# Fused cross-attention and MoE kernel: DVE ordering on the weighted-pair buffer, hand-combined mean and variance, an earlier logit-scaling step, and ordering of the reciprocal lengths

A Trainium2 kernel in raw Bass, reviewed for correctness before it was run.

## The reference

~~~python
import numpy as np
import jax
import jax.numpy as jnp
def _softmax(x, axis=-1):
    return jax.nn.softmax(x, axis=axis)
def _gelu(x):
    return jax.nn.gelu(x, approximate=True)
def _silu(x):
    return jax.nn.silu(x)
def _sigmoid(x):
    return jax.nn.sigmoid(x)
def _layernorm(x, axis=-1, eps=1e-05):
    m = jnp.mean(x, axis=axis, keepdims=True)
    v = jnp.var(x, axis=axis, keepdims=True)
    return (x - m) / jnp.sqrt(v + eps)
def _scatter_add(tgt, idx, src, axis=0):
    return tgt.at[idx].add(src)
def _segment_sum(src, seg, n):
    return jax.ops.segment_sum(src, seg, n)
kernel_name = 'mk_xattn_ffn_d1_seqx_r4_182020'
def setup_inputs(seed: int=0):
    np.random.seed(seed)
    _w = jnp.asarray
    def _rec_inputs():
        import jax
        import jax.numpy as jnp
        _rk = jax.random.key(seed)
        x = 0.0003765 + 1 * jax.random.normal(jax.random.fold_in(_rk, 1), (16, 256, 512), jnp.float32)
        _lenS = 256 - jax.random.randint(jax.random.fold_in(_rk, 7), (16,), 0, max(1, 256 // 4) + 1, jnp.int32)
        _lenS2 = 256 - jax.random.randint(jax.random.fold_in(_rk, 8), (16,), 0, max(1, 256 // 4) + 1, jnp.int32)
        _ctx_2048P = jax.random.normal(jax.random.fold_in(_rk, 11), (16, 16, 512), jnp.float32)
        _ctx_2048c = jax.random.dirichlet(jax.random.fold_in(_rk, 511), 0.3 * jnp.ones((16,), jnp.float32), (16, 256))
        _ctx_2048t = jnp.einsum('bsk,bkd->bsd', _ctx_2048c, _ctx_2048P)
        _ctx_2048t = _ctx_2048t * jax.lax.rsqrt(jnp.mean(jnp.square(_ctx_2048t)) + 1e-12) * 0.953939
        ctx_2048 = -0.000292821 + 1.00034 * (_ctx_2048t + 0.3 * jax.random.normal(jax.random.fold_in(_rk, 611), (16, 256, 512), jnp.float32))
        return (x, ctx_2048)
    x, ctx_2048 = _rec_inputs()
    def _L0_xattn_setup():
        import jax, jax.numpy as jnp
        import numpy as np
        key = jax.random.key(seed)
        k1, k2, k3, k4, k5 = jax.random.split(key, 5)
        B, D_MODEL, L = (2, 256, 512)
        HEAD_DIM = 8
        H = D_MODEL // HEAD_DIM
        return {'k': jax.random.normal(k1, (B, D_MODEL, L), dtype=jnp.float32), 'v': jax.random.normal(k2, (B, D_MODEL, L), dtype=jnp.float32), 'q': jax.random.normal(k3, (B, D_MODEL, L), dtype=jnp.float32), 'ssm_kernel': jax.random.normal(k4, (H, L), dtype=jnp.float32), 'D': jax.random.normal(k5, (H,), dtype=jnp.float32), 'head_dim': HEAD_DIM}
    _L0_xattn_all = _L0_xattn_setup()
    _L0_xattn_in = {k: v for k, v in _L0_xattn_all.items() if k in ('ssm_kernel', 'D')}
    del _L0_xattn_all
    def _L0_ffn_setup():
        import jax, jax.numpy as jnp
        import numpy as np
        IN_F, OUT_F = (512, 512)
        N_EXPERTS, RANK, TOP_K = (8, 128, 2)
        key = jax.random.key(seed)
        k_x, k_r, k_a, k_b = jax.random.split(key, 4)
        hidden_states = jax.random.normal(k_x, (4, 1024, IN_F), dtype=jnp.float32)
        router_w = jax.random.normal(k_r, (IN_F, N_EXPERTS), dtype=jnp.float32) * IN_F ** (-0.5)
        Wa = jax.random.normal(k_a, (N_EXPERTS, IN_F, RANK), dtype=jnp.float32) * IN_F ** (-0.5)
        Wb = jax.random.normal(k_b, (N_EXPERTS, RANK, OUT_F), dtype=jnp.float32) * RANK ** (-0.5)
        return {'hidden_states': hidden_states, 'router_w': router_w, 'Wa': Wa, 'Wb': Wb}
    _L0_ffn_all = _L0_ffn_setup()
    _L0_ffn_in = {k: v for k, v in _L0_ffn_all.items() if k in ('router_w', 'Wa', 'Wb')}
    del _L0_ffn_all
    return {'x': x, 'ctx_2048': ctx_2048, 'L0_xattn_ssm_kernel': _L0_xattn_in['ssm_kernel'], 'L0_xattn_D': _L0_xattn_in['D'], 'L0_ffn_router_w': _L0_ffn_in['router_w'], 'L0_ffn_Wa': _L0_ffn_in['Wa'], 'L0_ffn_Wb': _L0_ffn_in['Wb']}
def reference(x, ctx_2048, L0_xattn_ssm_kernel, L0_xattn_D, L0_ffn_router_w, L0_ffn_Wa, L0_ffn_Wb):
    import jax
    import jax.numpy as jnp
    def _L0_xattn_ref(k, v, q, ssm_kernel, D, head_dim):
        import jax, jax.numpy as jnp
        import numpy as np
        B, HD, L = k.shape
        H = HD // head_dim
        fft_size = 2 * L
        k_ = k.reshape(B, H, head_dim, L)
        v_ = v.reshape(B, H, head_dim, L)
        q_ = q.reshape(B, H, head_dim, L)
        kv = jnp.einsum('bhil,bhjl->bijhl', k_, v_)
        kv_f = jnp.fft.rfft(kv, n=fft_size)
        kernel_f = jnp.fft.rfft(ssm_kernel, n=fft_size)
        y = jnp.fft.irfft(kv_f * kernel_f, n=fft_size)[..., :L]
        out = y + kv * D[None, None, None, :, None]
        out = jnp.einsum('bijhl,bhil->bjhl', out, q_)
        out = jnp.transpose(out, (0, 2, 1, 3)).reshape(B, H * head_dim, L)
        return out.astype(k.dtype)
    def _L0_ffn_ref(hidden_states, router_w, Wa, Wb):
        import jax, jax.numpy as jnp
        import numpy as np
        IN_F, OUT_F = (512, 512)
        N_EXPERTS, RANK, TOP_K = (8, 128, 2)
        B, S, D = hidden_states.shape
        x = hidden_states.reshape(-1, D)
        norm = jnp.maximum(jnp.linalg.norm(x, axis=-1, keepdims=True), 1e-12)
        router_logits = x / norm @ router_w
        routing_weights = jax.nn.softmax(router_logits.astype(jnp.float32), axis=-1)
        rw, selected_experts = jax.lax.top_k(routing_weights, TOP_K)
        rw = rw / jnp.sum(rw, axis=-1, keepdims=True)
        rw = rw.astype(hidden_states.dtype)
        combine = jnp.sum(jax.nn.one_hot(selected_experts, N_EXPERTS, dtype=rw.dtype) * rw[..., None], axis=1)
        out = jnp.zeros((x.shape[0], OUT_F), dtype=hidden_states.dtype)
        for e in range(N_EXPERTS):
            out = out + combine[:, e, None] * (x @ Wa[e] @ Wb[e])
        return out.reshape(B, S, OUT_F)
    x = x + _L0_xattn_ref(ctx_2048, ctx_2048, _layernorm(x, axis=-1), L0_xattn_ssm_kernel, L0_xattn_D, 8)
    x = x + _L0_ffn_ref(_layernorm(x, axis=-1), L0_ffn_router_w, L0_ffn_Wa, L0_ffn_Wb)
    return x
_drawn_inputs = setup_inputs
def setup_inputs(seed=0):
    import zlib
    import numpy as np
    out = dict(_drawn_inputs(seed))
    spreads = {}
    factors = {'L0_ffn_router_w': 5.157, 'L0_ffn_Wa': 4.433, 'L0_ffn_Wb': 4.433}
    for name, (base, spread) in spreads.items():
        noise = np.random.default_rng([zlib.crc32(name.encode()), seed]).standard_normal(out[name].shape)
        drawn = base * np.exp(spread * noise) if base else spread * noise
        out[name] = jnp.asarray(drawn.astype(out[name].dtype))
    for name, factor in factors.items():
        out[name] = (out[name] * factor).astype(out[name].dtype)
    return out
~~~

## The kernel before

This version failed with a data race:

~~~text
RaceCondition: Single-core race (core 0)
WRITE(w) without proper synchronization with prior op READ(w) which is DVE instruction #39, but this WRITE is only synchronized with DVE instructions through #38.
Prior Instruction I-2407 : DVE TensorTensor wait:S[sum_steps]>=8 out=[dt.float32@att_set+24:[[512, 128], [64, 8], [1, 40]]] in=[dt.float32@w_set+248:[[2304, 128], [288, 8], [1, 40]], dt.float32@w_set+128:[[2304, 128], [288, 8], [1, 40]]] op=AluOpType.add  update:S[sum_steps]++1
Current Instruction I-2412 : DVE TensorTensor wait:S[q_sums]>=8 out=[dt.float32@w_set:[[2304, 128], [1, 288]]] in=[dt.float32@y00_set:[[512, 128], [1, 288]], dt.float32@qs_set+2496:[[4992, 128], [1, 288]]] op=AluOpType.mult 
~~~

~~~python
from contextlib import ExitStack
import concourse.bass as bass
from concourse import mybir
F32 = mybir.dt.float32
F32R = mybir.dt.float32r
ALU = mybir.AluOpType
ACT = mybir.ActivationFunctionType
AX_X = mybir.AxisListType.X
P = 128
B = 16
HD = 8
H = 32
L = 512
NB = L // P
HALF = 2
BH = B // HALF
CH = HD * BH
REC = 36 * BH
D4 = 3 * CH
D0 = D4 + CH // 2
QREC = REC + 3 * BH
CREC = CH + 3 * BH
NREC = NB * HALF
G = 4
NG = H // G
T = G * P
E = 8
RANK = 128
EPS = 1e-5
HUGE = 3.0e38
USES = E + G
PAD = P + L
STEPS = [[], [("T", 0)], [("T", 1)], [("T", 2)],
         [("T", 3), ("L", 0)], [("R", 0)], [("S", 0)], [("S", 1), ("S", 2)],
         [("S", 3)], [("S", 4)], [("S", 5)], [("S", 6), ("S", 7)],
         [("O", 0)], [("O", 1)], [("O", 2)], [("O", 3)]]
def head(g, s):
    return g * G + s
def loads(g, s, ring):
    return g * (G // ring) + s // ring + 1
def before(g, s, n):
    return isinstance(g, int) and head(g, s) < n
SUMS = 10
ROUTE = 17
def build(nc, x_t, c_t, taps, skip, w_r, w_a, w_b, consts, select, out_t):
    padded = nc.dram_tensor("padded_taps", [H, PAD], F32, kind="Internal").ap()
    with ExitStack() as ctx:
        def sb(name, shape, dt=F32):
            return ctx.enter_context(nc.sbuf_tensor(name, shape, dt))
        def sem(name):
            return ctx.enter_context(nc.semaphore(name))
        def bank(name):
            return ctx.enter_context(nc.psum_tensor(name, [P, 512], F32))
        cst = sb("cst", [P, P + E])
        ident, preference = cst[:, 0:P], cst[:, P:P + E]
        sel_f = sb("sel_f", [40, E, P])
        sel = sb("sel", [40, E, P], F32R)
        minus_half = sb("minus_half", [P, G])
        wa = sb("wa", [P, NB, E, RANK])
        wb = sb("wb", [P, E, L])
        wr = sb("wr", [P, NB, E])
        kp = sb("kp", [H, PAD])
        skips = sb("skips", [H, 1])
        x_in = sb("x_in", [P, G, L])
        c_in = sb("c_in", [P, 2, NREC, CREC])
        toep = sb("toep", [P, 2, L])
        csum4 = sb("csum4", [P, NREC, CH // 2])
        csum2 = sb("csum2", [P, NREC, CH // 4])
        csum1 = sb("csum1", [P, NREC, BH])
        csum = sb("csum", [P, NREC, BH])
        cdiff = sb("cdiff", [P, NREC, CH])
        pair = sb("pair", [P, 2, NREC, REC])
        qn = sb("qn", [P, L])
        qs = sb("qs", [P, 2, NREC, QREC])
        w = sb("w", [P, NREC, REC])
        u = sb("u", [P, NREC, CH])
        att = sb("att", [P, NREC, CH])
        stat1 = sb("stat1", [P, 6])
        mv1 = sb("mv1", [P, 2, 2])
        ve1 = sb("ve1", [P, 2])
        rstd1 = sb("rstd1", [P, 2])
        x2 = sb("x2", [P, G, L])
        stat2 = sb("stat2", [P, 6])
        mv2 = sb("mv2", [P, G, 2])
        ve2 = sb("ve2", [P, G])
        rstd2 = sb("rstd2", [P, G])
        nn = sb("nn", [P, G])
        nn2 = sb("nn2", [P, G])
        rlen = sb("rlen", [P, G])
        xn = sb("xn", [P, 2, L])
        xn_t = sb("xn_t", [P, NB, T])
        res = sb("res", [P, G, L])
        lg = sb("lg", [P, 6, G, E])
        red = sb("red", [P, 6, G])
        ex = sb("ex", [P, G, E])
        comb = sb("comb", [P, G, E])
        comb_t = sb("comb_t", [40, T], F32R)
        cw = sb("cw", [P, 2, T])
        hs = sb("hs", [P, E, T])
        y_ps = [[bank(f"y{i}{f}") for f in range(HALF)] for i in range(2)]
        t_ps = bank("t_ps")
        m_ps = bank("m_ps")
        e_ps = [bank("e0"), bank("e1")]
        s_const, s_w, s_taps = sem("const_loaded"), sem("weights_loaded"), sem("taps_loaded")
        s_pad0, s_padd, s_padw = sem("pad_zeroed"), sem("skip_added"), sem("padded_written")
        s_x = [sem(f"x_loaded{i}") for i in range(G)]
        s_c = [sem(f"c_loaded{i}") for i in range(2)]
        s_t = [sem(f"toep_loaded{i}") for i in range(2)]
        s_sel, s_selr, s_half = sem("comb_rows_zeroed"), sem("select_rounded"), sem("minus_half_ready")
        s_bn, s_mv1, s_ve1, s_rstd1 = sem("stats1"), sem("meanvar1"), sem("var_eps1"), sem("rstd1_ready")
        s_cs, s_csum, s_cd, s_pair = sem("channel_sum_steps"), sem("channel_sum"), sem("channel_diff"), sem("pairs_ready")
        s_qn, s_qT, s_qev, s_qs = sem("q_normed"), sem("q_transposed"), sem("q_evacuated"), sem("q_sums")
        s_y, s_wt = sem("conv_done"), sem("weighted")
        s_sum, s_att = sem("sum_steps"), sem("att_transposed")
        s_x2, s_bn2, s_mv2, s_ve2 = sem("x2_ready"), sem("stats2"), sem("meanvar2"), sem("var_eps2")
        s_rs2, s_nn0, s_nn, s_rl = sem("rstd2_ready"), sem("length_part"), sem("squared_length"), sem("rlength_ready")
        s_res, s_xn, s_xT, s_xev = sem("residual_kept"), sem("xn_ready"), sem("xn_transposed"), sem("xn_evacuated")
        s_lg, s_rt, s_ex = sem("logits"), sem("routing_steps"), sem("exp_done")
        s_cT, s_cH, s_cL = sem("combine_transposed"), sem("combine_high"), sem("combine_low")
        s_cb, s_cc = sem("combine_spread"), sem("combine_copied")
        s_e, s_eu = sem("expert_done"), sem("expert_used")
        s_out = [sem(f"stored{i}") for i in range(G)]
        block = ctx.enter_context(nc.Block())
        def run(eng, group):
            group(0, convs=True, experts=False, last=False)
            group(1, convs=True, experts=True, last=False)
            with eng.Fori(2, NG - 1) as g:
                group(g, convs=True, experts=True, last=False)
            group(NG - 1, convs=True, experts=True, last=True)
            group(NG, convs=False, experts=True, last=True)
        @block.sync
        def _(sp):
            def load_x(g, s):
                if not before(g, s, G):
                    sp.wait_ge(s_x2, head(g, s - G) + 1)
                sp.dma_start(x_in[:, s % G, :], x_t[head(g, s)]).then_inc(s_x[s % G], 16)
            def load_c(g, s):
                if not before(g, s, 2):
                    sp.wait_ge(s_pair, 2 * (head(g, s) - 1))
                sp.dma_start(c_in[:, s % 2], c_t[head(g, s)].rearrange("p (n c) -> p n c", n=NREC))\
                    .then_inc(s_c[s % 2], 16)
            def load_toeplitz(g, s):
                if not before(g, s, 2):
                    sp.wait_ge(s_y, NB * (head(g, s) - 1))
                sp.dma_start(toep[:, s % 2, :], bass.AP(padded.tensor, head(g, s) * PAD + 1, [[1, P], [1, L]]))\
                    .then_inc(s_t[s % 2], 16)
            load_x(0, 0)
            sp.dma_start(cst[:], consts).then_inc(s_const, 16)
            load_c(0, 0)
            sp.wait_ge(s_pad0, 1)
            sp.dma_start(kp[:, P:PAD], taps).then_inc(s_taps, 16)
            sp.dma_start(skips[:], skip).then_inc(s_taps, 16)
            load_x(0, 1)
            load_c(0, 1)
            sp.wait_ge(s_padd, 1)
            sp.dma_start(padded, kp[:]).then_inc(s_padw, 16)
            load_x(0, 2)
            sp.wait_ge(s_padw, 16)
            load_toeplitz(0, 0)
            sp.dma_start(sel_f[:], select).then_inc(s_w, 16)
            for n in range(NB):
                sp.dma_start(wa[:, n], w_a[:, n * P:(n + 1) * P, :].rearrange("e p n -> p e n")).then_inc(s_w, 16)
            sp.dma_start(wb[:], w_b.rearrange("e p n -> p e n")).then_inc(s_w, 16)
            sp.dma_start(wr[:], w_r.rearrange("(c p) e -> p c e", p=P)).then_inc(s_w, 16)
            def group(g, convs, experts, last):
                for s in range(G):
                    if convs and not (last and s + 1 >= G):
                        load_toeplitz(g, s + 1)
                    if convs and not (last and s + 2 >= G):
                        load_c(g, s + 2)
                    if convs and not (last and s + 3 >= G):
                        load_x(g, s + 3)
                if experts:
                    for i in range(G):
                        sp.wait_ge(s_eu, USES * (g - 1) + E + i + 1)
                        sp.dma_start(out_t[head(g - 1, i)], res[:, i, :]).then_inc(s_out[i], 16)
            run(sp, group)
            for i in range(G):
                sp.wait_ge(s_out[i], 16 * NG)
        @block.gpsimd
        def _(pool):
            def power(out, base, done):
                nc.gpsimd.tensor_tensor(out, base, minus_half[:, 0:1], ALU.pow).then_inc(done, 1)
            def prep(g, s):
                h = head(g, s)
                pool.wait_ge(s_c[s % 2], 16 * loads(g, s, 2))
                if not before(g, s, 1):
                    pool.wait_ge(s_cd, h)
                c = c_in[:, s % 2]
                nc.gpsimd.tensor_tensor(csum4[:], c[:, :, 0:32], c[:, :, 32:64], ALU.add).then_inc(s_cs, 1)
                pool.wait_ge(s_cs, 3 * h + 1)
                nc.gpsimd.tensor_tensor(csum2[:], csum4[:, :, 0:16], csum4[:, :, 16:32], ALU.add).then_inc(s_cs, 1)
                pool.wait_ge(s_cs, 3 * h + 2)
                nc.gpsimd.tensor_tensor(csum1[:], csum2[:, :, 0:8], csum2[:, :, 8:16], ALU.add).then_inc(s_cs, 1)
                pool.wait_ge(s_cs, 3 * h + 3)
                nc.gpsimd.tensor_scalar(csum[:], csum1[:], 0.5, None, ALU.mult).then_inc(s_csum, 1)
                pool.wait_ge(s_ve1, h + 1)
                power(rstd1[:, s % 2:s % 2 + 1], ve1[:, s % 2:s % 2 + 1], s_rstd1)
            def q_sums(g, s):
                pool.wait_ge(s_qev, 2 * head(g, s) + 2)
                q = qs[:, s % 2]
                for d in (1, 2, 3):
                    nc.gpsimd.tensor_tensor(q[:, :, (d - 1) * CH:d * CH], q[:, :, D0:D0 + CH],
                                            q[:, :, D0 + d * BH:D0 + d * BH + CH], ALU.add).then_inc(s_qs, 1)
                nc.gpsimd.tensor_tensor(q[:, :, D4:D0], q[:, :, D0:D0 + 32], q[:, :, D0 + 32:D0 + 64], ALU.add)\
                    .then_inc(s_qs, 1)
            def lengths(g, s):
                h, i = head(g, s), s % G
                pool.wait_ge(s_ve2, h + 1)
                power(rstd2[:, i:i + 1], ve2[:, i:i + 1], s_rs2)
                pool.wait_ge(s_nn, h + 1)
                power(rlen[:, i:i + 1], nn2[:, i:i + 1], s_rl)
            nc.gpsimd.memset(minus_half[:], -0.5).then_inc(s_half, 1)
            nc.gpsimd.memset(comb_t[:].bitcast(F32), 0.0).then_inc(s_sel, 1)
            pool.wait_ge(s_half, 1)
            prep(0, 0)
            q_sums(0, 0)
            def group(g, convs, experts, last):
                for s in range(G):
                    if convs and not (last and s == G - 1):
                        prep(g, s + 1)
                    if (convs or s == 0) and not before(g, s, 1):
                        lengths(g, s - 1)
                    if convs and not (last and s == G - 1):
                        q_sums(g, s + 1)
            run(pool, group)
        @block.scalar
        def _(act):
            def q_out(g, s):
                h = head(g, s)
                act.wait_ge(s_qT, h + 1)
                if not before(g, s, 2):
                    act.wait_ge(s_wt, NB * (h - 1))
                src = t_ps[:].rearrange("p (n c) -> p n c", n=NREC)
                nc.scalar.copy(qs[:, s % 2, :, D0:D0 + CH], src).then_inc(s_qev, 1)
                nc.scalar.copy(qs[:, s % 2, :, REC:QREC], src[:, :, 0:3 * BH]).then_inc(s_qev, 1)
            def keep(g, i):
                act.wait_ge(s_x2, head(g - 1, i) + 1)
                if not before(g, 0, 2 * G):
                    act.wait_ge(s_out[i], 16 * (g - 1))
                nc.scalar.copy(res[:, i, :], x2[:, i, :]).then_inc(s_res, 1)
            def xn_out(g, i):
                act.wait_ge(s_xT, head(g - 1, i) + 1)
                nc.scalar.copy(xn_t[:, :, i * P:(i + 1) * P], m_ps[:].rearrange("p (c t) -> p c t", c=NB))\
                    .then_inc(s_xev, 1)
            def route(g):
                act.wait_ge(s_rt, ROUTE * (g - 1) + 3)
                nc.scalar.activation(ex[:], lg[:, 1], ACT.Exp).then_inc(s_ex, 1)
                act.wait_ge(s_cT, g)
                if before(g, 0, 2 * G):
                    act.wait_ge(s_sel, 1)
                nc.scalar.copy(comb_t[0:E, :], m_ps[0:E, :]).then_inc(s_cH, 1)
            def spread(g, e):
                act.wait_ge(s_cb, E * (g - 1) + e + 1)
                if e >= 2:
                    act.wait_ge(s_eu, USES * (g - 1) + e - 1)
                nc.scalar.copy(cw[:, e % 2, :], m_ps[:]).then_inc(s_cc, 1)
            def group(g, convs, experts, last):
                for s in range(G):
                    for r in range(NB):
                        if r == 2 and convs and not (last and s == G - 1):
                            q_out(g, s + 1)
                        for what, n in STEPS[s * NB + r] if experts else ():
                            if what == "T":
                                keep(g, n)
                                xn_out(g, n)
                            if what == "R":
                                route(g)
                            if what == "S":
                                spread(g, n)
            q_out(0, 0)
            run(act, group)
        @block.tensor
        def _(pe):
            def transpose_blocks(out, block_of, done):
                for n in range(NB):
                    turned = pe.matmul(out[:, n * P:(n + 1) * P], block_of(n), ident, start=(n == 0),
                                       stop=(n == NB - 1), is_transpose=True, skip_group_check=True)
                turned.then_inc(done, 1)
            def turn_q(g, s):
                h = head(g, s)
                pe.wait_ge(s_qn, h + 1)
                if not before(g, s, 2):
                    pe.wait_ge(s_x2, h - 1)
                transpose_blocks(t_ps, lambda n: qn[:, n * P:(n + 1) * P], s_qT)
            def convolve(g, s, r):
                h = head(g, s)
                if r == 0:
                    pe.wait_ge(s_t[s % 2], 16 * loads(g, s, 2))
                    pe.wait_ge(s_pair, 2 * (h + 1))
                if not (before(g, s, 1) and r < 2):
                    pe.wait_ge(s_wt, NB * h + r - 1)
                for f in range(HALF):
                    for n in range(r + 1):
                        product = pe.matmul(y_ps[r % 2][f][:, 0:REC], toep[:, s % 2, (r - n) * P:(r - n + 1) * P],
                                            pair[:, s % 2, n * HALF + f, :], start=(n == 0), stop=(n == r))
                product.then_inc(s_y, 1)
            def turn_attention(g, s):
                h = head(g, s)
                pe.wait_ge(s_sum, SUMS * (h + 1))
                pe.wait_ge(s_qev, 2 * min(h + 2, H) if isinstance(g, int) else 2 * (h + 2))
                transpose_blocks(t_ps, lambda n: att[:, n * HALF:(n + 1) * HALF, :], s_att)
            def turn_x(g, i):
                pe.wait_ge(s_xn, head(g - 1, i) + 1)
                if i > 0:
                    pe.wait_ge(s_xev, head(g - 1, i))
                elif not before(g, 0, 2 * G):
                    pe.wait_ge(s_cc, E * (g - 1))
                transpose_blocks(m_ps, lambda n: xn[:, i % 2, n * P:(n + 1) * P], s_xT)
            def logits(g):
                pe.wait_ge(s_xev, G * g)
                if before(g, 0, 2 * G):
                    pe.wait_ge(s_w, 16 * (NB + 3))
                for i in range(G):
                    for n in range(NB):
                        product = pe.matmul(m_ps[:, i * E:(i + 1) * E], xn_t[:, n, i * P:(i + 1) * P], wr[:, n, :],
                                            start=(i == 0 and n == 0), stop=(n == NB - 1), skip_group_check=True)
                product.then_inc(s_lg, 1)
            def turn_combine(g):
                pe.wait_ge(s_rt, ROUTE * g)
                for i in range(G):
                    turned = pe.matmul(m_ps[0:E, i * P:(i + 1) * P], comb[:, i, :], ident, start=(i == 0),
                                       stop=(i == G - 1), is_transpose=True, skip_group_check=True)
                turned.then_inc(s_cT, 1)
            def expert_bank(g, n):
                if n >= 2 or not before(g, 0, 2 * G):
                    pe.wait_ge(s_eu, USES * (g - 1) + n - 1)
            def hidden(g, e):
                if e == 0:
                    pe.wait_ge(s_cL, g)
                    if before(g, 0, 2 * G):
                        pe.wait_ge(s_selr, 1)
                else:
                    pe.wait_ge(s_cc, E * (g - 1) + e)
                pe.matmul(m_ps[:], sel[:, e, :], comb_t[:], start=True, stop=True).then_inc(s_cb, 1)
                expert_bank(g, e)
                for n in range(NB):
                    product = pe.matmul(e_ps[e % 2][:], wa[:, n, e, :], xn_t[:, n, :], start=(n == 0), stop=(n == NB - 1))
                product.then_inc(s_e, 1)
            def outputs(g, i):
                expert_bank(g, E + i)
                if i == 0:
                    pe.wait_ge(s_eu, USES * (g - 1) + E)
                for e in range(E):
                    product = pe.matmul(e_ps[i % 2][:], hs[:, e, i * P:(i + 1) * P], wb[:, e, :],
                                        start=(e == 0), stop=(e == E - 1))
                product.then_inc(s_e, 1)
            def group(g, convs, experts, last):
                for s in range(G):
                    for r in range(NB):
                        if convs:
                            convolve(g, s, r)
                        if r == 0 and (convs or s == 0) and not before(g, s, 1):
                            turn_attention(g, s - 1)
                        if r == 2 and convs and not (last and s == G - 1):
                            turn_q(g, s + 1)
                        for what, n in STEPS[s * NB + r] if experts else ():
                            if what == "T":
                                turn_x(g, n)
                            if what == "L":
                                logits(g)
                            if what == "R":
                                turn_combine(g)
                            if what == "S":
                                hidden(g, n)
                            if what == "O":
                                outputs(g, n)
            pe.wait_ge(s_const, 16)
            turn_q(0, 0)
            run(pe, group)
        @block.vector
        def _(dve):
            def moments(g, s):
                h, k = head(g, s), s % 2
                dve.wait_ge(s_x[s % G], 16 * loads(g, s, G))
                nc.vector.bn_stats(stat1[:], x_in[:, s % G, :]).then_inc(s_bn, 1)
                dve.wait_ge(s_bn, h + 1)
                nc.vector.bn_aggr(mv1[:, k, :], stat1[:]).then_inc(s_mv1, 1)
                dve.wait_ge(s_mv1, h + 1)
                nc.vector.tensor_scalar(ve1[:, k:k + 1], mv1[:, k, 1:2], EPS, None, ALU.add).then_inc(s_ve1, 1)
            def norm_q(g, s):
                h, k = head(g, s), s % 2
                dve.wait_ge(s_rstd1, h + 1)
                if not before(g, s, 1):
                    dve.wait_ge(s_qT, h)
                nc.vector.tensor_scalar(qn[:], x_in[:, s % G, :], mv1[:, k, 0:1], rstd1[:, k:k + 1],
                                        ALU.subtract, ALU.mult).then_inc(s_qn, 1)
            def pairs(g, s):
                h, k = head(g, s), s % 2
                c = c_in[:, k]
                dve.wait_ge(s_csum, h + 1)
                if not before(g, s, 1):
                    dve.wait_ge(s_pair, 2 * h)
                nc.vector.tensor_tensor(
                    cdiff[:].rearrange("p n (k b) -> p n k b", b=BH), c[:, :, 0:CH].rearrange("p n (k b) -> p n k b", b=BH),
                    csum[:].unsqueeze(2).to_broadcast([P, NREC, HD, BH]), ALU.subtract).then_inc(s_cd, 1)
                if not before(g, s, 2):
                    dve.wait_ge(s_y, NB * (h - 1))
                for d in (1, 2, 3):
                    nc.vector.tensor_tensor(pair[:, k, :, (d - 1) * CH:d * CH], c[:, :, 0:CH],
                                            c[:, :, d * BH:d * BH + CH], ALU.mult)
                nc.vector.tensor_tensor(pair[:, k, :, D4:D0], c[:, :, 0:32], c[:, :, 32:64], ALU.mult).then_inc(s_pair, 1)
                dve.wait_ge(s_cd, h + 1)
                nc.vector.scalar_tensor_tensor(pair[:, k, :, D0:REC], cdiff[:], 2.0, c[:, :, 0:CH], ALU.mult, ALU.mult).then_inc(s_pair, 1)
            def weigh(g, s, r):
                h = head(g, s)
                dve.wait_ge(s_y, NB * h + r + 1)
                if r == 0:
                    dve.wait_ge(s_qs, NB * (h + 1))
                for f in range(HALF):
                    n = r * HALF + f
                    weighted = nc.vector.tensor_tensor(w[:, n, :], y_ps[r % 2][f][:, 0:REC], qs[:, s % 2, n, 0:REC], ALU.mult)
                weighted.then_inc(s_wt, 1)
            def sum_pairs(g, s):
                h = head(g, s)
                a = w[:, :, D0:REC]
                a2 = a.rearrange("p n (t c) -> p n t c", t=2)
                first = SUMS * h
                def add(out, in0, in1, after):
                    if after:
                        dve.wait_ge(s_sum, first + after)
                    nc.vector.tensor_tensor(out, in0, in1, ALU.add).then_inc(s_sum, 1)
                dve.wait_ge(s_wt, NB * (h + 1))
                add(a, a, w[:, :, 0:CH], 0)
                add(u[:], w[:, :, CH:2 * CH], w[:, :, 2 * CH:D4], 0)
                add(a2, a2, w[:, :, D4:D0].unsqueeze(2).to_broadcast([P, NREC, 2, CH // 2]), 1)
                add(a, a, u[:], 3)
                for d in (1, 2, 3):
                    k, lo, after = d * BH, (d - 1) * CH, 2 * d + 2
                    out = a
                    if d == 3:
                        out = att[:]
                        if not before(g, s, 1):
                            dve.wait_ge(s_att, h)
                    add(out[:, :, k:CH], a[:, :, k:CH], w[:, :, lo:lo + CH - k], after)
                    add(out[:, :, 0:k], a[:, :, 0:k], w[:, :, lo + CH - k:lo + CH], after)
            def residual(g, s):
                h, i = head(g, s), s % G
                dve.wait_ge(s_att, h + 1)
                if not before(g, s, G):
                    dve.wait_ge(s_res, h - G + 1)
                nc.vector.tensor_tensor(x2[:, i, :], t_ps[:], x_in[:, i, :], ALU.add).then_inc(s_x2, 1)
                dve.wait_ge(s_x2, h + 1)
                nc.vector.bn_stats(stat2[:], x2[:, i, :]).then_inc(s_bn2, 1)
                dve.wait_ge(s_bn2, h + 1)
                nc.vector.bn_aggr(mv2[:, i, :], stat2[:]).then_inc(s_mv2, 1)
                dve.wait_ge(s_mv2, h + 1)
                nc.vector.tensor_scalar(ve2[:, i:i + 1], mv2[:, i, 1:2], EPS, None, ALU.add).then_inc(s_ve2, 1)
                dve.wait_ge(s_rs2, h + 1)
                nc.vector.scalar_tensor_tensor(nn[:, i:i + 1], rstd2[:, i:i + 1], rstd2[:, i:i + 1], mv2[:, i, 1:2],
                                               ALU.mult, ALU.mult).then_inc(s_nn0, 1)
                dve.wait_ge(s_nn0, h + 1)
                nc.vector.tensor_scalar(nn2[:, i:i + 1], nn[:, i:i + 1], float(L), 1e-24, ALU.mult, ALU.max).then_inc(s_nn, 1)
            def norm_x(g, i):
                n = head(g - 1, i)
                dve.wait_ge(s_rs2, n + 1)
                if i >= 2 or not before(g, 0, 2 * G):
                    dve.wait_ge(s_xT, n - 1)
                nc.vector.tensor_scalar(xn[:, i % 2, :], x2[:, i, :], mv2[:, i, 0:1], rstd2[:, i:i + 1],
                                        ALU.subtract, ALU.mult).then_inc(s_xn, 1)
            def route(g):
                first = ROUTE * (g - 1)
                done = [0]
                wide = lambda a: a.unsqueeze(2).to_broadcast([P, G, E])
                lower = preference.unsqueeze(1).to_broadcast([P, G, E])
                def step(ins):
                    done[0] += 1
                    ins.then_inc(s_rt, 1)
                    dve.wait_ge(s_rt, first + done[0])
                dve.wait_ge(s_lg, g)
                dve.wait_ge(s_rl, G * g)
                step(nc.vector.tensor_tensor(lg[:, 0], m_ps[:, 0:G * E].rearrange("p (i e) -> p i e", i=G), wide(rlen[:]), ALU.mult))
                step(nc.vector.tensor_reduce(red[:, 0], lg[:, 0], AX_X, ALU.max))
                step(nc.vector.tensor_tensor(lg[:, 1], lg[:, 0], wide(red[:, 0]), ALU.subtract))
                step(nc.vector.scalar_tensor_tensor(lg[:, 2], lg[:, 1], 0.0, lower, ALU.is_ge, ALU.mult))
                step(nc.vector.tensor_reduce(red[:, 1], lg[:, 2], AX_X, ALU.max))
                step(nc.vector.tensor_tensor(lg[:, 3], lg[:, 2], wide(red[:, 1]), ALU.is_equal))
                step(nc.vector.scalar_tensor_tensor(lg[:, 4], lg[:, 3], -HUGE, lg[:, 1], ALU.mult, ALU.add))
                step(nc.vector.tensor_reduce(red[:, 2], lg[:, 4], AX_X, ALU.max))
                step(nc.vector.tensor_tensor(lg[:, 5], lg[:, 4], wide(red[:, 2]), ALU.is_equal))
                step(nc.vector.tensor_tensor(lg[:, 2], lg[:, 5], lower, ALU.mult))
                step(nc.vector.tensor_reduce(red[:, 3], lg[:, 2], AX_X, ALU.max))
                step(nc.vector.tensor_tensor(lg[:, 4], lg[:, 2], wide(red[:, 3]), ALU.is_equal))
                step(nc.vector.tensor_tensor(lg[:, 0], lg[:, 3], lg[:, 4], ALU.add))
                dve.wait_ge(s_ex, g)
                step(nc.vector.tensor_tensor(lg[:, 5], ex[:], lg[:, 0], ALU.mult))
                step(nc.vector.reduce_sum(red[:, 4], lg[:, 5], AX_X))
                step(nc.vector.reciprocal(red[:, 5], red[:, 4]))
                step(nc.vector.tensor_tensor(comb[:], lg[:, 5], wide(red[:, 5]), ALU.mult))
                dve.wait_ge(s_cH, g)
                nc.vector.tensor_tensor(comb_t[32:32 + E, :], m_ps[0:E, :], comb_t[0:E, :].bitcast(F32), ALU.subtract)\
                    .then_inc(s_cL, 1)
            def weigh_hidden(g, e):
                dve.wait_ge(s_e, USES * (g - 1) + e + 1)
                dve.wait_ge(s_cc, E * (g - 1) + e + 1)
                nc.vector.tensor_tensor(hs[:, e, :], e_ps[e % 2][:], cw[:, e % 2, :], ALU.mult).then_inc(s_eu, 1)
            def finish(g, i):
                dve.wait_ge(s_e, USES * (g - 1) + E + i + 1)
                dve.wait_ge(s_res, head(g - 1, i) + 1)
                nc.vector.tensor_tensor(res[:, i, :], e_ps[i % 2][:], res[:, i, :], ALU.add).then_inc(s_eu, 1)
            nc.vector.memset(kp[:, 0:P], 0.0).then_inc(s_pad0, 1)
            moments(0, 0)
            dve.wait_ge(s_taps, 32)
            nc.vector.tensor_tensor(kp[:, P:P + 1], kp[:, P:P + 1], skips[:], ALU.add).then_inc(s_padd, 1)
            norm_q(0, 0)
            pairs(0, 0)
            def group(g, convs, experts, last):
                for s in range(G):
                    more = convs and not (last and s == G - 1)
                    for r in range(NB):
                        if convs:
                            weigh(g, s, r)
                        if r == 0 and more:
                            moments(g, s + 1)
                        if r == 1 and (convs or s == 0) and not before(g, s, 1):
                            residual(g, s - 1)
                        if r == 1 and more:
                            norm_q(g, s + 1)
                        if r == 2 and more:
                            pairs(g, s + 1)
                        if r == NB - 1 and convs:
                            sum_pairs(g, s)
                        if experts and s == 0:
                            norm_x(g, r)
                        if before(g, 0, 1) and s == 1 and r == 0:
                            dve.wait_ge(s_w, 16 * (NB + 3))
                            nc.vector.tensor_copy(sel[:], sel_f[:]).then_inc(s_selr, 1)
                        for what, n in STEPS[s * NB + r] if experts else ():
                            if what == "R":
                                route(g)
                            if what == "S":
                                weigh_hidden(g, n)
                            if what == "O":
                                finish(g, n)
            run(dve, group)
def kernel(x, ctx_2048, L0_xattn_ssm_kernel, L0_xattn_D, L0_ffn_router_w, L0_ffn_Wa, L0_ffn_Wb):
    import numpy as np
    import concourse.bacc as bacc
    from concourse.bass_utils import run_bass_kernel_spmd
    x_t = np.asarray(x).reshape(HALF, BH, H, HD, L).transpose(2, 0, 3, 1, 4).reshape(H, P, L)
    c = np.asarray(ctx_2048).reshape(HALF, BH, H, HD, NB, P)[..., ::-1].transpose(2, 5, 4, 0, 3, 1)
    c_t = np.concatenate([c, c[:, :, :, :, 0:3]], axis=4).reshape(H, P, NREC * CREC)
    consts = np.concatenate([np.eye(P, dtype=np.float32),
                             np.tile(np.arange(E, 0, -1, dtype=np.float32), (P, 1))], axis=1)
    select = np.zeros((40, E, P), np.float32)
    for e in range(E):
        select[e, e] = select[32 + e, e] = 1.0
    ins = {"x_t": x_t, "c_t": c_t, "taps": np.asarray(L0_xattn_ssm_kernel), "skip": np.asarray(L0_xattn_D).reshape(H, 1),
           "w_r": np.asarray(L0_ffn_router_w), "w_a": np.asarray(L0_ffn_Wa), "w_b": np.asarray(L0_ffn_Wb),
           "consts": consts, "select": select}
    nc = bacc.Bacc("TRN2", target_bir_lowering=False, num_devices=1)
    arrays, args = {}, []
    for name, a in ins.items():
        a = np.ascontiguousarray(a)
        arrays[f"in_{name}_dram"] = a
        args.append(nc.dram_tensor(f"in_{name}_dram", a.shape, mybir.dt.from_np(a.dtype), kind="ExternalInput").ap())
    args.append(nc.dram_tensor("out_dram", [H, P, L], F32, kind="ExternalOutput").ap())
    build(nc, *args)
    r = run_bass_kernel_spmd(nc, [arrays], core_ids=[0])
    got = np.asarray(r.results[0]["out_dram"]).reshape(H, HALF, HD, BH, L)
    return np.ascontiguousarray(got.transpose(1, 3, 0, 2, 4).reshape(B, H * HD, L))
~~~

## The change

The change orders each head's first write into `w` behind the previous head's pair sums. It replaces `bn_aggr` with a few small DVE operations that merge the two halves of `bn_stats`, so the sum of squared deviations also feeds the token-length computation. Scaling of the router logits moves to the step where the logits are made, and GpSimd holds back new reciprocal lengths until that scaling has read the old ones. The halving of the channel sum becomes a `tensor_tensor` against a constant tile.

~~~diff
--- before.py
+++ after.py
@@ -65,8 +65,9 @@
         c_in = sb("c_in", [P, 2, NREC, CREC])
         toep = sb("toep", [P, 2, L])
         csum4 = sb("csum4", [P, NREC, CH // 2])
         csum2 = sb("csum2", [P, NREC, CH // 4])
+        half = sb("half", [P, NREC, BH])
         csum1 = sb("csum1", [P, NREC, BH])
         csum = sb("csum", [P, NREC, BH])
         cdiff = sb("cdiff", [P, NREC, CH])
         pair = sb("pair", [P, 2, NREC, REC])
@@ -75,14 +76,14 @@
         w = sb("w", [P, NREC, REC])
         u = sb("u", [P, NREC, CH])
         att = sb("att", [P, NREC, CH])
         stat1 = sb("stat1", [P, 6])
-        mv1 = sb("mv1", [P, 2, 2])
+        mom1, mean1, dev1 = sb("mom1", [P, 2, 5]), sb("mean1", [P, 2]), sb("dev1", [P, 2])
         ve1 = sb("ve1", [P, 2])
         rstd1 = sb("rstd1", [P, 2])
         x2 = sb("x2", [P, G, L])
         stat2 = sb("stat2", [P, 6])
-        mv2 = sb("mv2", [P, G, 2])
+        mom2, mean2, dev2 = sb("mom2", [P, G, 5]), sb("mean2", [P, G]), sb("dev2", [P, G])
         ve2 = sb("ve2", [P, G])
         rstd2 = sb("rstd2", [P, G])
         nn = sb("nn", [P, G])
         nn2 = sb("nn2", [P, G])
@@ -106,14 +107,14 @@
         s_x = [sem(f"x_loaded{i}") for i in range(G)]
         s_c = [sem(f"c_loaded{i}") for i in range(2)]
         s_t = [sem(f"toep_loaded{i}") for i in range(2)]
         s_sel, s_selr, s_half = sem("comb_rows_zeroed"), sem("select_rounded"), sem("minus_half_ready")
-        s_bn, s_mv1, s_ve1, s_rstd1 = sem("stats1"), sem("meanvar1"), sem("var_eps1"), sem("rstd1_ready")
+        s_bn, s_mo1, s_ve1, s_rstd1 = sem("stats1"), sem("meanvar1"), sem("var_eps1"), sem("rstd1_ready")
         s_cs, s_csum, s_cd, s_pair = sem("channel_sum_steps"), sem("channel_sum"), sem("channel_diff"), sem("pairs_ready")
         s_qn, s_qT, s_qev, s_qs = sem("q_normed"), sem("q_transposed"), sem("q_evacuated"), sem("q_sums")
         s_y, s_wt = sem("conv_done"), sem("weighted")
         s_sum, s_att = sem("sum_steps"), sem("att_transposed")
-        s_x2, s_bn2, s_mv2, s_ve2 = sem("x2_ready"), sem("stats2"), sem("meanvar2"), sem("var_eps2")
+        s_x2, s_bn2, s_mo2, s_ve2 = sem("x2_ready"), sem("stats2"), sem("meanvar2"), sem("var_eps2")
         s_rs2, s_nn0, s_nn, s_rl = sem("rstd2_ready"), sem("length_part"), sem("squared_length"), sem("rlength_ready")
         s_res, s_xn, s_xT, s_xev = sem("residual_kept"), sem("xn_ready"), sem("xn_transposed"), sem("xn_evacuated")
         s_lg, s_rt, s_ex = sem("logits"), sem("routing_steps"), sem("exp_done")
         s_cT, s_cH, s_cL = sem("combine_transposed"), sem("combine_high"), sem("combine_low")
@@ -192,10 +193,10 @@
                 nc.gpsimd.tensor_tensor(csum2[:], csum4[:, :, 0:16], csum4[:, :, 16:32], ALU.add).then_inc(s_cs, 1)
                 pool.wait_ge(s_cs, 3 * h + 2)
                 nc.gpsimd.tensor_tensor(csum1[:], csum2[:, :, 0:8], csum2[:, :, 8:16], ALU.add).then_inc(s_cs, 1)
                 pool.wait_ge(s_cs, 3 * h + 3)
-                nc.gpsimd.tensor_scalar(csum[:], csum1[:], 0.5, None, ALU.mult).then_inc(s_csum, 1)
-                pool.wait_ge(s_ve1, h + 1)
+                nc.gpsimd.tensor_tensor(csum[:], csum1[:], half[:], ALU.mult).then_inc(s_csum, 1)
+                pool.wait_ge(s_ve1, 2 * h + 2)
                 power(rstd1[:, s % 2:s % 2 + 1], ve1[:, s % 2:s % 2 + 1], s_rstd1)
             def q_sums(g, s):
                 pool.wait_ge(s_qev, 2 * head(g, s) + 2)
                 q = qs[:, s % 2]
@@ -205,15 +206,18 @@
                 nc.gpsimd.tensor_tensor(q[:, :, D4:D0], q[:, :, D0:D0 + 32], q[:, :, D0 + 32:D0 + 64], ALU.add)\
                     .then_inc(s_qs, 1)
             def lengths(g, s):
                 h, i = head(g, s), s % G
-                pool.wait_ge(s_ve2, h + 1)
+                pool.wait_ge(s_ve2, 2 * h + 2)
                 power(rstd2[:, i:i + 1], ve2[:, i:i + 1], s_rs2)
                 pool.wait_ge(s_nn, h + 1)
+                if s >= 0 and not before(g, 0, G):
+                    pool.wait_ge(s_rt, ROUTE * (g - 1) + 1)
                 power(rlen[:, i:i + 1], nn2[:, i:i + 1], s_rl)
             nc.gpsimd.memset(minus_half[:], -0.5).then_inc(s_half, 1)
+            nc.gpsimd.memset(half[:], 0.5).then_inc(s_half, 1)
             nc.gpsimd.memset(comb_t[:].bitcast(F32), 0.0).then_inc(s_sel, 1)
-            pool.wait_ge(s_half, 1)
+            pool.wait_ge(s_half, 2)
             prep(0, 0)
             q_sums(0, 0)
             def group(g, convs, experts, last):
                 for s in range(G):
@@ -369,22 +373,32 @@
             turn_q(0, 0)
             run(pe, group)
         @block.vector
         def _(dve):
+            def variance(row, k, h, to, s_stats, s_steps, s_done):
+                stat, mom, mean, dev, ve = to
+                m = mom[:, k]
+                nc.vector.bn_stats(stat[:], row).then_inc(s_stats, 1)
+                dve.wait_ge(s_stats, h + 1)
+                nc.vector.tensor_tensor(m[:, 0:3], stat[:, 0:3], stat[:, 3:6], ALU.add).then_inc(s_steps, 1)
+                nc.vector.tensor_tensor(m[:, 3:4], stat[:, 1:2], stat[:, 4:5], ALU.subtract).then_inc(s_steps, 1)
+                dve.wait_ge(s_steps, 3 * h + 2)
+                nc.vector.tensor_scalar(mean[:, k:k + 1], m[:, 1:2], 0.5, None, ALU.mult)
+                nc.vector.scalar_tensor_tensor(m[:, 4:5], m[:, 3:4], L / 4, m[:, 3:4], ALU.mult, ALU.mult).then_inc(s_steps, 1)
+                dve.wait_ge(s_steps, 3 * h + 3)
+                nc.vector.tensor_tensor(dev[:, k:k + 1], m[:, 4:5], m[:, 2:3], ALU.add).then_inc(s_done, 1)
+                dve.wait_ge(s_done, 2 * h + 1)
+                nc.vector.tensor_scalar(ve[:, k:k + 1], dev[:, k:k + 1], 1.0 / L, EPS, ALU.mult, ALU.add).then_inc(s_done, 1)
             def moments(g, s):
                 h, k = head(g, s), s % 2
                 dve.wait_ge(s_x[s % G], 16 * loads(g, s, G))
-                nc.vector.bn_stats(stat1[:], x_in[:, s % G, :]).then_inc(s_bn, 1)
-                dve.wait_ge(s_bn, h + 1)
-                nc.vector.bn_aggr(mv1[:, k, :], stat1[:]).then_inc(s_mv1, 1)
-                dve.wait_ge(s_mv1, h + 1)
-                nc.vector.tensor_scalar(ve1[:, k:k + 1], mv1[:, k, 1:2], EPS, None, ALU.add).then_inc(s_ve1, 1)
+                variance(x_in[:, s % G, :], k, h, (stat1, mom1, mean1, dev1, ve1), s_bn, s_mo1, s_ve1)
             def norm_q(g, s):
                 h, k = head(g, s), s % 2
                 dve.wait_ge(s_rstd1, h + 1)
                 if not before(g, s, 1):
                     dve.wait_ge(s_qT, h)
-                nc.vector.tensor_scalar(qn[:], x_in[:, s % G, :], mv1[:, k, 0:1], rstd1[:, k:k + 1],
+                nc.vector.tensor_scalar(qn[:], x_in[:, s % G, :], mean1[:, k:k + 1], rstd1[:, k:k + 1],
                                         ALU.subtract, ALU.mult).then_inc(s_qn, 1)
             def pairs(g, s):
                 h, k = head(g, s), s % 2
                 c = c_in[:, k]
@@ -406,8 +420,10 @@
                 h = head(g, s)
                 dve.wait_ge(s_y, NB * h + r + 1)
                 if r == 0:
                     dve.wait_ge(s_qs, NB * (h + 1))
+                    if not before(g, s, 1):
+                        dve.wait_ge(s_sum, SUMS * h)
                 for f in range(HALF):
                     n = r * HALF + f
                     weighted = nc.vector.tensor_tensor(w[:, n, :], y_ps[r % 2][f][:, 0:REC], qs[:, s % 2, n, 0:REC], ALU.mult)
                 weighted.then_inc(s_wt, 1)
@@ -440,37 +456,36 @@
                 if not before(g, s, G):
                     dve.wait_ge(s_res, h - G + 1)
                 nc.vector.tensor_tensor(x2[:, i, :], t_ps[:], x_in[:, i, :], ALU.add).then_inc(s_x2, 1)
                 dve.wait_ge(s_x2, h + 1)
-                nc.vector.bn_stats(stat2[:], x2[:, i, :]).then_inc(s_bn2, 1)
-                dve.wait_ge(s_bn2, h + 1)
-                nc.vector.bn_aggr(mv2[:, i, :], stat2[:]).then_inc(s_mv2, 1)
-                dve.wait_ge(s_mv2, h + 1)
-                nc.vector.tensor_scalar(ve2[:, i:i + 1], mv2[:, i, 1:2], EPS, None, ALU.add).then_inc(s_ve2, 1)
+                variance(x2[:, i, :], i, h, (stat2, mom2, mean2, dev2, ve2), s_bn2, s_mo2, s_ve2)
                 dve.wait_ge(s_rs2, h + 1)
-                nc.vector.scalar_tensor_tensor(nn[:, i:i + 1], rstd2[:, i:i + 1], rstd2[:, i:i + 1], mv2[:, i, 1:2],
+                nc.vector.scalar_tensor_tensor(nn[:, i:i + 1], rstd2[:, i:i + 1], rstd2[:, i:i + 1], dev2[:, i:i + 1],
                                                ALU.mult, ALU.mult).then_inc(s_nn0, 1)
                 dve.wait_ge(s_nn0, h + 1)
-                nc.vector.tensor_scalar(nn2[:, i:i + 1], nn[:, i:i + 1], float(L), 1e-24, ALU.mult, ALU.max).then_inc(s_nn, 1)
+                nc.vector.tensor_scalar(nn2[:, i:i + 1], nn[:, i:i + 1], 1e-24, None, ALU.max).then_inc(s_nn, 1)
             def norm_x(g, i):
                 n = head(g - 1, i)
                 dve.wait_ge(s_rs2, n + 1)
                 if i >= 2 or not before(g, 0, 2 * G):
                     dve.wait_ge(s_xT, n - 1)
-                nc.vector.tensor_scalar(xn[:, i % 2, :], x2[:, i, :], mv2[:, i, 0:1], rstd2[:, i:i + 1],
+                nc.vector.tensor_scalar(xn[:, i % 2, :], x2[:, i, :], mean2[:, i:i + 1], rstd2[:, i:i + 1],
                                         ALU.subtract, ALU.mult).then_inc(s_xn, 1)
+            def scale_logits(g):
+                dve.wait_ge(s_lg, g)
+                dve.wait_ge(s_rl, G * g)
+                nc.vector.tensor_tensor(lg[:, 0], m_ps[:, 0:G * E].rearrange("p (i e) -> p i e", i=G),
+                                        rlen[:].unsqueeze(2).to_broadcast([P, G, E]), ALU.mult).then_inc(s_rt, 1)
             def route(g):
                 first = ROUTE * (g - 1)
-                done = [0]
+                done = [1]
                 wide = lambda a: a.unsqueeze(2).to_broadcast([P, G, E])
                 lower = preference.unsqueeze(1).to_broadcast([P, G, E])
                 def step(ins):
                     done[0] += 1
                     ins.then_inc(s_rt, 1)
                     dve.wait_ge(s_rt, first + done[0])
-                dve.wait_ge(s_lg, g)
-                dve.wait_ge(s_rl, G * g)
-                step(nc.vector.tensor_tensor(lg[:, 0], m_ps[:, 0:G * E].rearrange("p (i e) -> p i e", i=G), wide(rlen[:]), ALU.mult))
+                dve.wait_ge(s_rt, first + 1)
                 step(nc.vector.tensor_reduce(red[:, 0], lg[:, 0], AX_X, ALU.max))
                 step(nc.vector.tensor_tensor(lg[:, 1], lg[:, 0], wide(red[:, 0]), ALU.subtract))
                 step(nc.vector.scalar_tensor_tensor(lg[:, 2], lg[:, 1], 0.0, lower, ALU.is_ge, ALU.mult))
                 step(nc.vector.tensor_reduce(red[:, 1], lg[:, 2], AX_X, ALU.max))
@@ -525,8 +540,10 @@
                         if before(g, 0, 1) and s == 1 and r == 0:
                             dve.wait_ge(s_w, 16 * (NB + 3))
                             nc.vector.tensor_copy(sel[:], sel_f[:]).then_inc(s_selr, 1)
                         for what, n in STEPS[s * NB + r] if experts else ():
+                            if what == "L":
+                                scale_logits(g)
                             if what == "R":
                                 route(g)
                             if what == "S":
                                 weigh_hidden(g, n)
~~~

## The check

The check is the build for the chip, then a run in the instruction-level simulator with its race detector on. The run must end, and the outputs must be finite and agree with the reference within bounds. The ways it can end:

A. it passes
B. a data race: two accesses to the same memory (SBUF, PSUM or DRAM) that nothing orders, a PSUM bank conflict among them
C. a semaphore race: a wait that different increments can meet, or an increment or clear that is not ordered with a wait and can change what the wait sees
D. deadlock or hang: instructions wait on each other for ever, whether the build finds the cycle, the simulator stops, or the run times out
E. NaN or inf turns up in an output or on the way
F. wrong values: finite, but they differ from the reference by more than the check allows
G. a read of memory that was never written or still holds another tile's data, or an access out of bounds
H. the build refuses the kernel: no space, an operand or instruction that the hardware rules do not allow, or a check of the builder such as low-precision accumulation
I. the chip stops the program with an error

## The review, before the run

**The reported race.** `sum_pairs` issues 4 + 3·2 = 10 adds, which equals `SUMS`. `weigh` at r = 0 now waits `s_sum >= SUMS * h`, so adds 9 and 10 of head h-1, the last readers of `w`, are complete. The Trainium skill's VectorE page says the pipeline drain does not make same-engine dependencies safe, so this wait is needed. The wait sits only at r = 0, but r = 1..3 follow it in the queue. `u` and `att` are covered by the step waits and `s_att >= h`.

**`variance`.**
- Counts: `s_steps` gains 3 per head, with waits at 3h+2 and 3h+3. `s_done` gains 2, with DVE waiting at 2h+1 and Pool at `2 * h + 2`, in both `prep` and `lengths`.
- `mean` has no increment of its own. The `m[:, 4:5]` instruction behind it does, and consumers reach it through `s_rstd1` or `s_rs2`.
- `stat` reuse: its readers are awaited at 3h+2.
- `mean1` slot reuse: `moments(h+2)` follows `weigh(h+1, 0)`. That waits `s_qs`, which reaches back through Pool, ACT and PE to `norm_q(h+1)`.
- `mean2`, `dev2` and `x2` reuse: `scale_logits` waits `s_lg`, which implies that all four `norm_x` have finished. `s_res` covers ACT's read of `x2`.
- Numerics: each half holds 256 elements, so the cross term is d²·256·256/512 = 128·d², which is `L / 4`. `dev` equals L·var, so dropping `float(L)` from `nn2` is right. This rests on `bn_stats` giving count, mean and count·variance for each half.

**`rlen`.**
- `scale_logits(g)` reads all four columns after `s_rl >= G * g`.
- `lengths(g, 0..2)` waits `ROUTE * (g - 1) + 1`, the increment made by `scale_logits`.
- `lengths(g, -1)` skips this wait. Its column 3 was last read by `scale_logits(g-1)`, which Pool already awaited in `lengths(g-1, 0)`.
- Group 0 has no earlier reader.

**Route count.** One increment in `scale_logits` plus 16 in `route` gives 17. ACT's wait for +3 still lands on `lg[:, 1]`, and PE's `ROUTE * g` on `comb`.

**Deadlock.** This is the place to trust least, because `scale_logits` now stalls DVE at (s=1, r=0).
- It needs `logits(g)`, which needs `norm_x(g,3)` and `sum_pairs(g,0)`, both issued on DVE at (0,3).
- It needs `xn_out(g,3)` on ACT, whose `keep` waits on stores from group g-1.
- It needs `lengths(g,-1)`, fed by `residual(g,-1)` at (0,1).
- Every input precedes it.
- Pool's new wait in `lengths(g,0)` comes after `prep(g,2)`. `residual(g,0)` follows `scale_logits` on DVE, so there is no cycle.
- At g = 8 only `lengths(8,-1)` runs.

**Unchanged paths traced.**
- `y_ps`: `s_wt >= NB*h + r - 1` is exactly `weigh(h, r-2)`.
- `t_ps`: `turn_q` waits `s_x2`, and `turn_attention` waits `s_qev`. For `turn_q(0,1)`, `s_qn` carries the order through `weigh(0,0,0)`.
- `m_ps`: the uses chain through `s_xev`, `s_lg`, `s_rt`, `s_cH`, `s_cL` and `s_cc`.
- `e_ps`: the `expert_bank` counts match 12 uses per group. `hs`, `cw` and `res` close through `s_e`, `s_eu` and `s_out`.
- Eight PSUM banks are used. `start` is set only on the first write of each packed bank, which fits the zero-region rule on the skill's PSUM page.
- `half` is written before use (`s_half >= 2`). All 40 partitions of `comb_t` are zeroed.
- SBUF comes to about 173 KB per partition, which fits.
- `s_w` gets 7·16 and is awaited as `16 * (NB + 3)`.
- Toeplitz reads reach index 639 of 640.

**Algebra.** The sum of W(qi+qj) over pairs, plus qj(2Wjj − ΣW), reproduces the reference attention. Near-ties in top-2 are a small residual risk. The failing run stopped within the first two heads, so the later trips rest on this trace alone.

A 0.74, B 0.11, C 0.02, D 0.03, E 0.01, F 0.05, G 0.01, H 0.02, I 0.01

Forecast: A

## The result

The version passed the check.

## Why

**The reported race on `w` is closed by one wait.** In the failing run the read `w_set+248` is `D0 + 24` and the output is `att_set+24`. That is the first add of the `d == 3` trip of `sum_pairs` for head 0, the ninth of its ten adds, held by `sum_steps>=8`. The write reads `qs_set+2496`, which is slot 1, and waits `q_sums>=8`. It is therefore `weigh` of head 1 at r = 0, f = 0.

Nothing made it wait for adds nine and ten. The new line `dve.wait_ge(s_sum, SUMS * h)` demands 10 for head 1, and 4 + 3·2 = 10 increments exist per head. The writes at r = 1 to 3 come later on the same engine. A wait of `SUMS * h - 2` would have left the same report standing.

**Counts in `variance`.** `s_steps` rises by 3 per head against waits of `3 * h + 2` and `3 * h + 3`. `s_done` rises by 2, and Pool waits `2 * h + 2`. Had Pool kept `h + 1`, head 0 would have been released by the write of `dev`, before `ve` existed.

The write to `mean` has no increment. Its readers, `norm_q` and `norm_x`, wait on `s_rstd1` and `s_rs2`, which follow later DVE increments in the same chain. The race report counts in this way too, "through #38".

**Numerics.** With 256 elements in each half, `L / 4` = 128 is the weight on the squared mean difference. `dev` is then L times the variance. Dropping `float(L)` from `nn2` matches that. Leaving it in would have made the squared length 512 times too large, and the logits too small by a factor of about 22.6. The pass agrees with the assumed `bn_stats` layout.

**`rlen`.** `scale_logits` now sits at (s=1, r=0), ahead of `residual(g, 0)` at (1,1). Pool also waits `ROUTE * (g - 1) + 1` before it overwrites columns 0 to 2. Column 3 is written in `lengths(g, -1)`. Its earlier reader, `scale_logits(g-1)`, was awaited in `lengths(g-1, 0)`.

Before the change `residual(g, 0)` preceded `route(g)` in the same step, and Pool had no wait on the routing steps. A new length could therefore have replaced one still to be read. The failing run stopped in head 1, before any routing, so that hazard is not run.

**Route counts.** One increment in `scale_logits` plus sixteen in `route` gives 17. With `done = [0]` kept, each step would have waited one count short, and dependent steps would have lost their order.

**No cycle.** On DVE, `scale_logits` follows `norm_x(g,3)` and `sum_pairs(g,0)`, both at (0,3), and `residual(g,-1)` at (0,1). Those feed PE's `turn_x(g,3)`, PE's `turn_attention(g,0)`, which stands ahead of `logits(g)` in PE's order, and Pool's `lengths(g,-1)`. In `lengths(g,0)` Pool writes `rstd2` before the new wait, so DVE's `s_rs2` wait is not held by it.

**Not settled.** All edits were run together. It is not shown that the `rlen` wait is needed once the scaling has moved. Nor is it shown that `bn_aggr` or the scalar multiply on Pool would have failed.

## On a chip

The pass leaves open whether `bn_stats` on the chip fills its six fields as `variance` assumes, whether GpSimd's `pow` rounds closely enough to keep the same top-two experts, and how closely the float32r matmuls, which spread the finished combine weights, round there; nothing shown settles these. The waits in `variance` between a write and a read in consecutive DVE operations should matter there as well, since the Trainium skill's VectorE page reports stale reads on trn2 between consecutive DVE operations with no semaphore between them. That measurement is of reads after writes; the hazard on `w` is a write after a read, which it does not cover.

## The review in hindsight

The forecast was right. The deciding step was to count `sum_pairs` as "4 + 3·2 = 10 adds, which equals `SUMS`" and set that against the new wait, which covers the instructions in the race report.

It then did not stop at the reported fault. It recounted semaphores whose increments had changed or moved: 3 and 2 per head in `variance`, 1 + 16 in routing. It also followed `lengths(g, -1)`, the call that skips the new wait in every group after the first, back to an earlier wait that covers its column.

The doubt about a stall at (s=1, r=0) was reasonable, because the move puts a new wait earlier on DVE. Listing the main inputs in code order spoke against a cycle, and the pass bears that out. The numerics were settled by weights, with the `bn_stats` layout stated as an assumption, and the result bears it out. One argument reached too far: it rested the need for the wait on `w` on a rule measured for reads after writes, while that hazard is a write after a read. The race report is what supports the wait.

## What to carry to other kernels

When a race report names two instructions, decode their offsets and semaphore values to a buffer slice and a trip, then check that the new wait's count reaches the last reader and not merely one of them. When a change alters how often a semaphore is raised, recount every wait on it on every engine. When a consumer moves earlier in an engine's order, list its inputs on every engine in code order and look for a cycle. Check same-engine dependencies on VectorE too: here the race detector refused a write after a read on that one engine, with no wait to order the two.
